# A change to a kernel

A Trainium2 kernel in raw Bass. Each change is traced through the code before it is run; then its result is given, and at the end why.

## The inputs

From the reference program:

~~~python
kernel_name = 'mk_conv_attn_hybrid_d2_conv_nchw384_bd3b13'
~~~

The reference program's inputs, by name, type and shape:

~~~text
x: float32 [8, 384, 32, 32]
L0_conv_norm_w: float32 [384]
L0_conv_in_proj_w: float32 [768, 384]
L0_conv_conv1d_w: float32 [384, 4]
L0_conv_conv1d_b: float32 [384]
L0_conv_x_proj_w: float32 [56, 384]
L0_conv_dt_proj_w: float32 [384, 24]
L0_conv_dt_proj_b: float32 [384]
L0_conv_A_log: float32 [384, 16]
L0_conv_D_param: float32 [384]
L0_conv_out_proj_w: float32 [384, 384]
L0_conv_scale_mod: float32 [1]
L0_conv_dw_w: float32 [384, 3, 3]
L0_conv_dw_b: float32 [384]
L0_conv_res_scale: float32 [1]
L1_attn_Wq: float32 [384, 384]
L1_attn_bq: float32 [384]
L1_attn_Wk: float32 [384, 384]
L1_attn_bk: float32 [384]
L1_attn_Wv: float32 [384, 384]
L1_attn_bv: float32 [384]
L1_attn_Wo: float32 [384, 384]
L1_attn_bo: float32 [384]
L1_ffn_c_fc_1: float32 [1536, 32]
L1_ffn_c_fc_2: float32 [1, 12]
L1_ffn_c_proj_1: float32 [32, 1536]
L1_ffn_c_proj_2: float32 [12, 1]
~~~

## The kernel

This version passes the check below. Parts that the changes do not touch are left out, as marked.

~~~python
from contextlib import ExitStack
import concourse.bass as bass
from concourse import mybir
F32 = mybir.dt.float32
BF16 = mybir.dt.bfloat16
ALU = mybir.AluOpType
ACT = mybir.ActivationFunctionType
AX = mybir.AxisListType.X
NB, C, HH, WW = 8, 384, 32, 32
L = HH * WW
KT = C // 128
HALF = L // 2
NS = 16
NTAP = 4
RANK = 24
NH, DH = 6, 64
QT = L // 128
FF = 1536
NF = FF // 128
KI = 32
WP = WW + 2
UP = L + 2 * (NTAP - 1)
ROWS = 2 * NS * KT
DROWS = NS * KT
VK = KT - 1
NG2 = 2 * NS
NHB = 5
YIN = 16 * 2 * NS
LAG = 2
(V_NW, V_CB, V_DTB, V_D, V_DWB, V_BQ, V_BK, V_BV, V_BO) = range(9)
V_CW, V_DW, V_A = 9, 13, 22
NV = V_A + NS
GROUPS = []
for _h in range(0, NH, 2):
    for _g in (_h, _h + 1):
        GROUPS += [[(_g, QT - 1, 0)]] + [[(_g, i, 0), (_g, QT - 2 - i, 128 * (i + 1))] for i in range(QT // 2 - 1)]
    GROUPS.append([(_h, QT // 2 - 1, 0), (_h + 1, QT // 2 - 1, HALF)])
NG = len(GROUPS)
NPJ = 20
FGRP = 3
NFG = NF // FGRP
ITEMS = (
    [("step_bc", 0, 0.5)] + [("step_in", k, 0.5) for k in range(KT)]
    + [("step_log", 0, 1.0)] + [("step_sum", k, 0.4) for k in range(KT)]
    + [("ln_mean", 0, 0.8), ("ln_var", 0, 0.9), ("ln_scale", 0, 0.765)]
    + [("proj", t, (0.75, 0.75, 0.75, 0.75)[t // 6]) for t in range(NPJ)]
    + [x for p in range(NG + 1) for x in (("scores", p, 0.9), ("values", p, 0.9))]
    + [("ctx_t", g, 0.4) for g in range(6)]
    + [("wo", t, 0.75) for t in range(6)]
    + [("ln_mean", 1, 0.8), ("ln_var", 1, 0.9), ("ln_scale", 1, 0.9), ("mlp_in", 0, 1.395)]
    + [x for c in range(2) for x in [("mlp", c * (NFG + 1) + q, 1.6 if q < NFG else 1.6) for q in range(NFG + 1)]
       + [("mlp_out", c, 0.7)]]
    + [("next_square", 0, 0.8), ("next_mean", 0, 1.0), ("next_norm", 0, 1.0)]
)
def slots():
    total = sum(w for _, _, w in ITEMS)
    out, at = [[] for _ in range(ROWS)], 0.0
    for kind, n, w in ITEMS:
        out[min(ROWS - 1, int(at * ROWS / total))].append((kind, n))
        at += w
    return out
SLOTS = slots()
NEXT = ("next_square", "next_mean", "next_norm")
CROWDED = [n for n in range(1, NG + 1) if any({("values", n - 1), ("scores", n)} <= set(row) for row in SLOTS)]
STEP = ("step_bc", "step_in", "step_log", "step_sum")
ALONE = [(kind, n) for kind, n, _ in ITEMS if kind not in NEXT + STEP]
def beside(r, layer1, more):
    return [(kind, n) for kind, n in SLOTS[r] if kind in STEP or layer1 and (more or kind not in NEXT)]
def hybrid_block(nc, x, chan, scal, k128, k32, w_in, w_x, w_dt, w_out, wq, wk, wv, wo, fc1, fc2, pr1, pr2, kept, bc_rows, out):
    with ExitStack() as ctx:
        def sb(name, shape, dt=F32):
            return ctx.enter_context(nc.sbuf_tensor(name, shape, dt))
        def sem(name):
            return ctx.enter_context(nc.semaphore(name))
# ... lines 75 to 81 left out
        xp_w = sb("xp_w", [128, KT, 56])
        w_qp, w_ko, v_w = (sb(n, [128, KT, C]) for n in ("w_qp", "w_ko", "v_w"))
        q_w, op_w = w_qp, w_qp
        k_w, o_w = w_ko, w_ko
        fc_bf = sb("fc_bf", [128, FF], BF16)
        mixed = sb("mixed", [128, C])
# ... lines 88 to 105 left out
        fc_raw, fc_part = (t[:, 0:2, :].rearrange("p k t -> p (k t)")[:, 0:FF] for t in (zs, y))
        early = du_f[:, 0, 0:256]
        xa = sb("xa", [128, KT, L])
        xn_area = sb("xn_area", [128, KT * L])
# ... lines 110 to 115 left out
        def tiled(area):
            return area[:, 0:KT * L].rearrange("p (k t) -> p k t", k=KT)
        ip_w = xn_area[:, 0:KT * 2 * C].rearrange("p (k e) -> p k e", k=KT)
        xnp = area0[:, :].rearrange("p (k h w) -> p k h w", k=KT, h=HH + 2)
        up = area1[:, :].rearrange("p (k t) -> p k t", k=KT)
        uc_f = tiled(area2)
        xnext, xsq, rstd = tiled(area2), tiled(area1), prob
        gate = du_f
        soft = [[hb[0], hb[1], hb[2]], [tiled(area1)[:, k, :] for k in range(KT)]]
        uc = [uc_f, uc_b]
        du = [du_f, uc_b]
        xn1, xn2 = tiled(xn_area), tiled(area1)
        sq_of = [tiled(area0), tiled(area2)]
        lnx_of = [xn1, xn2]
        qT, kT, ctxT = tiled(area0), tiled(area1), tiled(area0)
        vtok = area2[:, :].rearrange("p (j c) -> p j c", j=QT)
        ctxk = xn_area[:, :].rearrange("p (j c) -> p j c", j=QT)
        hid = area0[:, 0:2 * FGRP * HALF].rearrange("p (s f t) -> p s f t", s=2, f=FGRP)
        pBC = [ctx.enter_context(nc.psum_tensor(f"pBC{i}", [128, L], F32)) for i in range(2)]
        pW = ctx.enter_context(nc.psum_tensor("pW", [128, 4, HALF], F32))
        bc_raw = [pt[64 * d:64 * d + 32, :] for d in range(2)]
        pS = pW[:, 0:2, :].rearrange("p b t -> p (b t)")
        pT = pW[:, 2:4, :].rearrange("p b t -> p (b t)")
        dt_bank = [pBC[0], pBC[1], pS, pT, pS, pT]
        consts_in, prep_act, prep_dve, prep_pe, prep_pool, fc_split = (
            sem(n) for n in ("consts_in", "prep_act", "prep_dve", "prep_pe", "prep_pool", "fc_split"))
        x_in, xn_in, win_in, out_dma, kept_out, kept_in = (
            sem(n) for n in ("x_in", "xn_in", "win_in", "out_dma", "kept_out", "kept_in"))
        pad_zero, sq_ready, ms_ready, ms_log, rstd_ready, xn_ready, ip_ready, ip_evac = (
            sem(n) for n in ("pad_zero", "sq_ready", "ms_ready", "ms_log", "rstd_ready", "xn_ready", "ip_ready",
                             "ip_evac"))
        dw_step, dwt_ready, dwp_step, sig_ready, loc_ready, xres_ready, cv_step, uc_ready = (
            sem(n) for n in ("dw_step", "dwt_ready", "dwp_step", "sig_ready", "loc_ready", "xres_ready",
                             "cv_step", "uc_ready"))
        xd_ready, xd_evac, yd_ready = (sem(n) for n in ("xd_ready", "xd_evac", "yd_ready"))
        dt_ready, relu_done, sp_abs, sp_exp, sp_ready, delta_ready, du_ready = (
            sem(n) for n in ("dt_ready", "relu_done", "sp_abs", "sp_exp", "sp_ready", "delta_ready", "du_ready"))
        da_ready, m1_done, scan_done, m2_done = (
            sem(n) for n in ("da_ready", "m1_done", "scan_done", "m2_done"))
        y_in = [sem(f"y_in{k}") for k in range(KT)]
        bc_out = [sem(f"bc_out{d}") for d in range(2)]
        b_in = [sem(f"b_in{i}") for i in range(2)]
        c_in = [sem(f"c_in{i}") for i in range(2)]
        q_in, k_in, op_in, o_in = (sem(n) for n in ("q_in", "k_in", "op_in", "o_in"))
        yz_ready, op_ready, xa_ready = (sem(n) for n in ("yz_ready", "op_ready", "xa_ready"))
        ln_mean, ln_xc, ln_sq, ln_var, ln_log, ln_rs, ln_xn, ln_xp = (
            sem(n) for n in ("ln_mean", "ln_xc", "ln_sq", "ln_var", "ln_log", "ln_rs", "ln_xn", "ln_xp"))
        pj_ready, pj_evac, s_ready, nmax_ready, p_ready, tr_ready, pt_ready, pv_done, rinv_ready, ctx_ready = (
            sem(n) for n in ("pj_ready", "pj_evac", "s_ready", "nmax_ready", "p_ready", "tr_ready", "pt_ready",
                             "pv_done", "rinv_ready", "ctx_ready"))
        ct_ready, ct_evac, wo_ready, wo_add = (sem(n) for n in ("ct_ready", "ct_evac", "wo_ready", "wo_add"))
        xr_ready, xr_step, fc_ready, h_ready, r_done, r_evac, fo_ready, x2_ready = (
            sem(n) for n in ("xr_ready", "xr_step", "fc_ready", "h_ready", "r_done", "r_evac", "fo_ready",
                             "x2_ready"))
        LOG_EXP = "natural_log_exp_and_others"
        def at(per, b, n):
            v = b * per + n
            return max(v, 0) if isinstance(v, int) else v
        def alone(b):
            return isinstance(b, int) and b == NB
        def scores_bank(b, n):
            return pBC[0] if alone(b) and n % 2 else pS
        def prob_bank(b, half):
            return pBC[1][:, half * HALF:(half + 1) * HALF] if alone(b) else pW[:, 2 + half, :]
        def latest(b):
            return min(b, NB - 1) if isinstance(b, int) else b
        def samples(eng, iteration):
            iteration(0, True, False, True)
            with eng.Fori(1, NB - 1) as b:
                iteration(b, True, True, True)
            iteration(NB - 1, True, True, False)
            iteration(NB, False, True, False)
        def rows():
            return [(r, r // DROWS, r % DROWS // KT, r % KT) for r in range(ROWS)]
        def flow(d, ap):
            return ap if d == 0 else ap[:, ::-1]
        block = ctx.enter_context(nc.Block())
        @block.sync
        def _(sp):
            def load_next(b):
                sp.dma_start(xnext, x[b].rearrange("(k p) t -> p k t", p=128)).then_inc(xn_in, 16)
            sp.dma_start(ip_w, w_in.rearrange("(k p) e -> p k e", p=128)).then_inc(win_in, 16)
            load_next(0)
            for dst, src in ((vec[:, :, :], chan.rearrange("(k p) v -> p k v", p=128)),
                             (consts[:, :], k128[:, 0:256]), (early[:, :], k128[:, 256:512]),
                             (small[0:1, 0:2], scal[:, :]),
                             (prob[0:KI, 0:2 * C], k32[:, :]),
                             (small[0:12, 2:3], fc2[:, :]),
                             (small[0:12, 3:4], pr2[:, :]),
                             (xp_w[:, :, :], w_x.rearrange("(k p) e -> p k e", p=128)),
                             (dt_w[0], w_dt[:, :]), (dt_w[1], w_dt[:, :]),
                             (v_w[:, :, :], wv.rearrange("(k p) e -> p k e", p=128)),
                             (fc_raw[0:KI, :], fc1[:, :]), (fc_raw[KI:2 * KI, :], fc1[:, :]),
                             (fc_raw[2 * KI:3 * KI, :], fc1[:, :]), (fc_raw[3 * KI:4 * KI, :], fc1[:, :]),
                             (pr_w[:, :, :], pr1.rearrange("(f p) i -> p f i", p=128))):
                sp.dma_start(dst, src).then_inc(consts_in, 16)
            def load_weight(dst, src, landed):
                sp.dma_start(dst[:, :, :], src.rearrange("(k p) e -> p k e", p=128)).then_inc(landed, 16)
            load_weight(op_w, w_out, op_in)
            load_weight(k_w, wk, k_in)
            def store_rows(b, d):
                sp.wait_ge(xd_evac, at(4, b, 2 * d + 2))
                sp.dma_start(bc_rows[d], bc_raw[d]).then_inc(bc_out[d], 16)
            def load_rows(b, g):
                d, n, s = g // NS, g % NS, g % 2
                sp.wait_ge(m1_done, at(ROWS, b, KT * (g - 1)))
                if g in (0, NS):
                    sp.wait_ge(bc_out[d], at(16, b, 16))
                sp.dma_start(b_row[s][:, :], bc_rows[d, n:n + 1, :].broadcast_to([128, L])).then_inc(b_in[s], 16)
                sp.wait_ge(m2_done, at(ROWS, b, KT * (g - 1)))
                sp.dma_start(c_row[s][:, :], bc_rows[d, NS + n:NS + n + 1, :].broadcast_to([128, L]))\
                  .then_inc(c_in[s], 16)
            def beside_rows(kind, n, b, more):
                a = b - 1
                if (kind, n) == ("proj", 5):
                    sp.wait_ge(pj_ready, at(NPJ, a, 6))
                    if not alone(b):
                        load_weight(op_w, w_out, op_in)
                elif (kind, n) == ("proj", 11):
                    sp.wait_ge(pj_ready, at(NPJ, a, 12))
                    load_weight(o_w, wo, o_in)
                elif (kind, n) == ("ctx_t", 5) and more:
                    sp.wait_ge(ct_evac, at(6, a, 6))
                    sp.dma_start(ip_w, w_in.rearrange("(k p) e -> p k e", p=128)).then_inc(win_in, 16)
                elif (kind, n) == ("wo", 5) and not alone(b):
                    sp.wait_ge(wo_ready, at(6, a, 6))
                    load_weight(k_w, wk, k_in)
                elif (kind, n) == ("ln_var", 1) and more:
                    sp.wait_ge(ln_var, at(4, a, 4))
                    load_next(b + 1)
                elif (kind, n) == ("mlp_out", 1):
                    sp.wait_ge(x2_ready, at(2, a, 2))
                    sp.dma_start(out[a].rearrange("(k p) t -> p k t", p=128), xa[:, :, :]).then_inc(out_dma, 16)
            def iteration(b, layer0, layer1, more):
                if layer0:
# ... lines 251 to 256 left out
                    sp.dma_start(kept.rearrange("(k p) t -> p k t", p=128), xres[:, :, :]).then_inc(kept_out, 16)
                    if more and not layer1:
                        sp.wait_ge(du_ready, at(6, b, 3))
                        load_next(b + 1)
# ... lines 261 to 270 left out
                    sp.wait_ge(op_ready, at(6, b, 6))
                    load_weight(q_w, wq, q_in)
                else:
                    for kind, n in ALONE:
                        beside_rows(kind, n, b, more)
            for b in range(NB + 1):
                iteration(b, b < NB, b > 0, b < NB - 1)
            sp.wait_ge(out_dma, 16 * NB)
            sp.wait_ge(win_in, 16 * (NB - 1))
            sp.wait_ge(xn_in, 16 * NB)
            sp.wait_ge(x_in, 16 * NB)
            sp.wait_ge(kept_out, 16 * NB)
            sp.wait_ge(kept_in, 16 * NB)
            sp.wait_ge(q_in, 16 * NB)
            sp.wait_ge(k_in, 16 * NB)
            sp.wait_ge(op_in, 16 * NB)
            sp.wait_ge(o_in, 16 * NB)
        NCONST = 16 * 16
        @block.tensor
        def _(pe):
            pe.wait_ge(consts_in, NCONST)
            rep = prob[0:12, C:2 * C]
            for k in range(KT):
                pe.matmul(pW[:, 0, k:k + 1], rep[:, 128 * k:128 * k + 128], small[0:12, 2:3], start=True, stop=True)
            pe.matmul(pW[0:KI, 1, 0:C], small[0:12, 3:4].broadcast_to([12, KI]), rep, start=True, stop=True)
            pe.wait_ge(prep_pool, 1)
            pe.matmul(pW[:, 2, 0:2], small[0:1, 32:33].broadcast_to([1, 128]), small[0:1, 0:2],
                      start=True, stop=True).then_inc(prep_pe, 1)
            pe.wait_ge(prep_dve, 1)
            def project(bank, w, cols, src, toks, done):
                for k in range(KT):
                    mm = pe.matmul(bank, w[:, k, cols], src[:, k, toks], start=(k == 0), stop=(k == KT - 1))
                mm.then_inc(done, 1)
            def in_project(b, part):
# ... lines 305 to 310 left out
                for t in range(6 * part, 6 * part + 6):
# ... lines 312 to 320 left out
                    mm.then_inc(ip_ready, 1)
            def average(bank, src, toks, done):
                for k in range(KT):
                    mm = pe.matmul(bank, ones_c, src[:, k, toks], start=(k == 0), stop=(k == KT - 1))
                mm.then_inc(done, 1)
            def step_size(b, d, k):
                g = KT * d + k
                pe.wait_ge(xd_evac, at(4, b, (1, 1, 2, 4, 4, 4)[g]))
                if g < 2:
                    pe.wait_ge(m2_done, at(ROWS, b, 0))
                if g >= 4:
                    pe.wait_ge(relu_done, at(6, b, g - 1))
                    pe.wait_ge(sp_abs, at(6, b, g - 1))
                for c in range(2):
                    mm = pe.matmul(dt_bank[g][:, c * HALF:(c + 1) * HALF], dt_w[d][:, 128 * k:128 * k + 128],
                                   dtr[d][:, c * HALF:(c + 1) * HALF], start=True, stop=True)
                mm.then_inc(dt_ready, 1)
            def scores(b, n):
                a, bank = b - 1, scores_bank(b, n)
                pe.wait_ge(pj_evac, at(NPJ, a, NPJ))
                if alone(b):
                    pe.wait_ge(m2_done, at(ROWS, a, ROWS))
                    if n >= 2:
                        pe.wait_ge(p_ready, at(NG, a, n - 1))
                elif n:
                    pe.wait_ge(p_ready, at(NG, a, n))
                for h, i, c0 in GROUPS[n]:
                    p0, end = DH * (h % 2), c0 + 128 * (i + 1)
                    q = qT[p0:p0 + DH, h // 2, 128 * i:128 * i + 128]
                    for lo, hi in ((c0, min(end, HALF)), (max(c0, HALF), end)):
                        if lo < hi:
                            pe.matmul(bank[:, lo:hi], q, kT[p0:p0 + DH, h // 2, lo - c0:hi - c0],
                                      start=True, stop=hi != end)
                    mm = pe.matmul(bank[:, end - 128:end], ident_bf[:, :], causal_bf[:, :], start=False, stop=True)
                mm.then_inc(s_ready, 1)
            def transpose_prob(b, g):
                a = b - 1
                pe.wait_ge(p_ready, at(NG, a, g + 1))
                for half in range(2):
                    if g:
                        pe.wait_ge(pt_ready, at(2 * NG, a, 2 * g - 1 + half))
                    if g and half and not alone(b):
                        pe.wait_ge(ctx_ready, at(NG, a, g))
                    for j in range(4):
                        mm = pe.transpose(prob_bank(b, half)[:, 128 * j:128 * j + 128],
                                          prob[:, half * HALF + 128 * j:half * HALF + 128 * j + 128], ident)
                    mm.then_inc(tr_ready, 1)
            def item(kind, n, b):
# ... lines 369 to 378 left out
                            pe.wait_ge(wo_add, at(6, a, 6))
                        average(pW[:, 2 * c, :], xa, slice(c * HALF, (c + 1) * HALF), ln_mean)
                elif kind == "ln_var":
                    for c in range(2):
                        pe.wait_ge(ln_sq, at(4, a, 2 * n + c + 1))
                        average(pW[:, 2 * c + 1, :], sq_of[n],
                                slice(c * HALF, (c + 1) * HALF), ln_var)
                elif kind == "proj":
                    if n == 0:
                        pe.wait_ge(q_in, at(16, a, 16))
                    elif n == 6:
                        pe.wait_ge(k_in, at(16, a, 16))
                    pe.wait_ge(ln_xn, at(2, a, 1))
                    pe.wait_ge(ln_xp, at(2, a, 1))
                    if n >= 4:
                        pe.wait_ge(pj_evac, at(NPJ, a, n - 3))
                    bank = pW[:, n % 4, :]
                    if n < 12:
                        m, c = n % 6 // 2, n % 2
                        project(bank, (q_w, k_w)[n // 6], slice(128 * m, 128 * m + 128), xn1,
                                slice(c * HALF, (c + 1) * HALF), pj_ready)
                    else:
                        j = n - 12
                        for k in range(KT):
                            mm = pe.matmul(bank[:, 0:C], xn1[:, k, 128 * j:128 * j + 128], v_w[:, k, :],
                                           start=(k == 0), stop=(k == KT - 1))
                        mm.then_inc(pj_ready, 1)
                elif kind == "scores" and alone(b):
                    if n:
                        transpose_prob(b, n - 1)
                    for m in ((0, 1) if n == 0 else (n + 1,)):
                        if m < NG:
                            scores(b, m)
                elif kind == "scores":
                    if n < NG:
                        scores(b, n)
                    if n:
                        transpose_prob(b, n - 1)
                elif kind == "values":
                    if n:
                        g = n - 1
                        pe.wait_ge(pt_ready, at(2 * NG, a, 2 * g + 2))
                        if alone(b):
                            pe.wait_ge(ctx_ready, at(NG, a, g))
                        for t, (h, i, c0) in enumerate(GROUPS[g]):
                            for j in range(i + 1):
                                mm = pe.matmul(pW[:, 3, DH * t:DH * t + DH], pt[:, c0 + 128 * j:c0 + 128 * j + 128],
                                               vtok[:, j, DH * h:DH * h + DH], start=(j == 0), stop=(j == i))
                        mm.then_inc(pv_done, 1)
                elif kind == "ctx_t":
                    m, c = n // 2, n % 2
                    pe.wait_ge(ctx_ready, at(NG, a, NG))
                    if n >= 4:
                        pe.wait_ge(ct_evac, at(6, a, n - 3))
# ... lines 433 to 436 left out
                elif kind == "wo":
                    m, c = n // 2, n % 2
                    if n == 0:
                        pe.wait_ge(o_in, at(16, a, 16))
                    pe.wait_ge(ct_evac, at(6, a, 6))
                    if n >= 4:
# ... lines 443 to 493 left out
            def iteration(b, layer0, layer1, more):
                if layer0:
# ... lines 496 to 517 left out
                    for t in range(6):
                        m, c = t // 2, t % 2
                        if t == 0:
                            pe.wait_ge(yz_ready, at(3, b, 3))
                            pe.wait_ge(op_in, at(16, b, 16))
                            pe.wait_ge(x2_ready, at(2, b, 0))
                            if more:
# ... lines 525 to 534 left out
        def _(act):
            act.wait_ge(consts_in, NCONST)
            act.wait_ge(prep_pool, 3)
            act.activation(vec[:, :, V_A:V_A + NS], vec[:, :, V_A:V_A + NS], ACT.Exp).then_inc(prep_act, 1)
            act.copy(ident_bf[:, :], ident)
            act.copy(causal_bf[:, :], early[:, 0:128]).then_inc(prep_act, 1)
            act.wait_ge(prep_dve, 1)
            def narrow_copies(b, d):
                act.wait_ge(xd_ready, at(2, b, d + 1))
                act.copy(dtr[d], pW[32:56, 2 * d:2 * d + 2, :].rearrange("p b t -> p (b t)")).then_inc(xd_evac, 1)
                act.copy(bc_raw[d], pW[0:32, 2 * d:2 * d + 2, :].rearrange("p b t -> p (b t)")).then_inc(xd_evac, 1)
            def soft_abs(b, d, k):
                if d == 0:
                    act.wait_ge(dwp_step, at(8, b, 8))
                    act.wait_ge(delta_ready, at(6, b, 0))
                else:
                    act.wait_ge(cv_step, at(24, b, 24))
                act.wait_ge(dt_ready, at(6, b, 3 * d + k + 1))
                act.activation(soft[d][k][:, :], dt_bank[KT * d + k][:, :], ACT.Abs,
                               bias=vec[:, k, V_DTB:V_DTB + 1]).then_inc(sp_abs, 1)
            def soft_exp(b, d, k):
                act.wait_ge(sp_abs, at(6, b, 3 * d + k + 1))
                act.activation(soft[d][k][:, :], soft[d][k][:, :], ACT.Exp, scale=-1.0).then_inc(sp_exp, 1)
            def soft_log(b, d, k):
                act.wait_ge(sp_exp, at(6, b, 3 * d + k + 1))
                act.activation(soft[d][k][:, :], soft[d][k][:, :], ACT.Ln, bias=1.0).then_inc(sp_ready, 1)
            def decay(b, r):
                d, k = r // DROWS, r % KT
                n = r % DROWS // KT
                act.wait_ge(m2_done, at(ROWS, b, r - 1))
                if r % DROWS < KT:
                    act.wait_ge(delta_ready, at(6, b, 3 * d + k + 1))
                act.activation(pBC[r % 2][:, :], delta[d][:, k, :], ACT.Exp,
                               scale=vec[:, k, V_A + n:V_A + n + 1]).then_inc(da_ready, 1)
            def tap(b, j):
                if j == 0:
                    act.wait_ge(xn_ready, at(3, b, 3))
                    act.wait_ge(m1_done, at(ROWS, b, 0))
                    for k in range(KT):
                        act.wait_ge(y_in[k], at(YIN, b, 0))
                if j > 2:
                    act.wait_ge(dwp_step, at(8, b, j - 2))
                win = xnp[:, VK, j // 3:j // 3 + HH, j % 3:j % 3 + WW]
                dst = gate[:, VK, :] if j == 0 else hb[j % 2][:, :]
                act.activation(dst.rearrange("p (h w) -> p h w", w=WW), win, ACT.Identity,
                               bias=vec[:, VK, V_DWB:V_DWB + 1] if j == 0 else 0.0,
                               scale=vec[:, VK, V_DW + j:V_DW + j + 1]).then_inc(dwt_ready, 1)
            def copy_u(b):
                for t in range(6):
                    m, c = t // 2, t % 2
                    act.wait_ge(ip_ready, at(12, b, t + 1))
                    act.wait_ge(pad_zero, at(6, b, 6))
                    act.copy(up[:, m, NTAP - 1 + c * HALF:NTAP - 1 + (c + 1) * HALF], pW[:, t % 4, :])\
                        .then_inc(ip_evac, 1)
                    if t >= 3:
                        tap(b, t - 3)
            def item(kind, n, b, early):
                a = b - 1
                if kind == "step_bc" and early:
                    narrow_copies(b, 1)
                elif kind == "step_in" and not early:
                    soft_abs(b, 1, n)
                    soft_exp(b, 1, n)
                    act.wait_ge(kept_out, at(16, b, 16))
                    act.activation(delta[1][:, n, :], dt_bank[KT + n][:, :], ACT.Relu,
                                   bias=vec[:, n, V_DTB:V_DTB + 1]).then_inc(relu_done, 1)
                elif kind == "step_log" and not early:
                    for k in range(KT):
                        soft_log(b, 1, k)
                elif kind == "ln_var" and early:
                    for c in range(2):
                        if n == 0:
# ... lines 607 to 609 left out
                        act.activation(sq_of[n][:, :, toks], lnx_of[n][:, :, toks], ACT.Square).then_inc(ln_sq, 1)
                elif kind == "ln_scale" and early:
                    if n == 0:
                        act.wait_ge(bc_out[0], at(16, latest(b), 16))
# ... lines 614 to 618 left out
                    for c in range(2):
                        act.wait_ge(ln_log, at(4, a, 2 * n + c + 1))
                        act.activation(prob[:, c * HALF:(c + 1) * HALF], prob[:, c * HALF:(c + 1) * HALF], ACT.Exp,
                                       scale=-0.5).then_inc(ln_rs, 1)
                elif kind == "proj" and not early:
                    act.wait_ge(pj_ready, at(NPJ, a, n + 1))
                    act.wait_ge(ln_var, at(4, a, 2))
                    bank = pW[:, n % 4, :]
                    if n < 12:
                        m, c = n % 6 // 2, n % 2
                        toks = slice(c * HALF, (c + 1) * HALF)
                        if n >= 6:
                            act.wait_ge(delta_ready, at(6, latest(b), 6))
                        if n < 6:
                            ev = act.activation(qT[:, m, toks], bank, ACT.Identity, bias=bq_s[:, m:m + 1], scale=0.125)
                        else:
                            ev = act.activation(kT[:, m, toks], bank, ACT.Identity, bias=vec[:, m, V_BK:V_BK + 1])
                    else:
                        ev = act.copy(vtok[:, n - 12, :], bank[:, 0:C])
                    ev.then_inc(pj_evac, 1)
                elif kind == "values" and early:
                    if n:
                        g = n - 1
                        for half in range(2):
                            act.wait_ge(tr_ready, at(2 * NG, a, 2 * g + half + 1))
                            if g:
                                act.wait_ge(pv_done, at(NG, a, g))
                            act.copy(pt[:, half * HALF:(half + 1) * HALF], prob_bank(b, half)).then_inc(pt_ready, 1)
                    if n < NG:
                        act.wait_ge(nmax_ready, at(NG, a, n + 1))
                        if n:
                            act.wait_ge(tr_ready, at(2 * NG, a, 2 * n))
                        else:
                            act.wait_ge(ln_xn, at(2, a, 1))
                            act.wait_ge(ln_xp, at(2, a, 1))
                        if n >= 2:
                            act.wait_ge(ctx_ready, at(NG, a, n - 1))
                        for t, (h, i, c0) in enumerate(GROUPS[n]):
                            st = 2 * (n % 2) + t
                            end = c0 + 128 * (i + 1)
                            ex = act.activation(prob[:, c0:end], scores_bank(b, n)[:, c0:end], ACT.Exp, bias=stat[:, 0, st:st + 1],
                                                accum_out=stat[:, 1, st:st + 1])
                        ex.then_inc(p_ready, 1)
                elif kind == "ctx_t" and not early:
                    m, c = n // 2, n % 2
                    act.wait_ge(ct_ready, at(6, a, n + 1))
                    act.activation(ctxT[:, m, c * HALF:(c + 1) * HALF], pW[:, n % 4, :], ACT.Identity,
                                   bias=vec[:, m, V_BV:V_BV + 1]).then_inc(ct_evac, 1)
                elif kind == "mlp_in" and not early:
                    act.wait_ge(xr_ready, at(2, a, 2))
                    act.wait_ge(pv_done, at(NG, a, NG))
                    act.copy(xr_a, pS).then_inc(xr_step, 1)
                elif kind == "mlp" and not early:
                    c, q = n // (NFG + 1), n % (NFG + 1)
                    g = c * NFG + q
                    if q < NFG:
# ... lines 675 to 677 left out
                        act.activation(hid[:, g % 2, :, :], pW[:, 0:FGRP, :], ACT.Gelu).then_inc(h_ready, 1)
                        if not alone(b):
                            act.preload_act_table_set(LOG_EXP)
                    else:
                        act.wait_ge(r_done, at(2 * NFG, a, g))
                        act.copy(rr[:, c * HALF:(c + 1) * HALF], pW[0:KI, 3, :]).then_inc(r_evac, 1)
                elif kind == "next_square" and early:
                    act.wait_ge(xn_in, at(16, b + 1, 16))
                    act.wait_ge(xr_ready, at(2, b, 0))
                    act.wait_ge(cv_step, at(24, b + 1, 0))
                    for k in range(KT):
                        act.activation(xsq[:, k, :], xnext[:, k, :], ACT.Square).then_inc(sq_ready, 1)
                elif kind == "next_mean" and not early:
                    act.wait_ge(ms_ready, at(2, b + 1, 2))
                    act.wait_ge(tr_ready, at(2 * NG, b, 0))
                    act.activation(rstd[:, :], pS, ACT.Ln, bias=eps6).then_inc(ms_log, 1)
                    act.wait_ge(ms_log, at(1, b + 1, 1))
# ... lines 695 to 747 left out
        def _(dve):
# ... lines 749 to 775 left out
            def relu(b, k):
                dve.wait_ge(sp_abs, at(6, b, k + 1))
                dve.wait_ge(da_ready, at(ROWS, b, 0))
                dve.tensor_scalar(delta[0][:, k, :], dt_bank[k][:, :], vec[:, k, V_DTB:V_DTB + 1], 0.0,
                                  ALU.add, ALU.max).then_inc(relu_done, 1)
            def soft_sum(b, d, k):
                dve.wait_ge(relu_done, at(6, b, 3 * d + k + 1))
                dve.wait_ge(sp_ready, at(6, b, 3 * d + k + 1))
                dve.tensor_tensor(delta[d][:, k, :], delta[d][:, k, :], soft[d][k][:, :], ALU.add)\
                   .then_inc(delta_ready, 1)
            def times_u(b, d, k):
                dve.wait_ge(delta_ready, at(6, b, 3 * d + k + 1))
                if d == 0:
                    dve.wait_ge(m1_done, at(ROWS, b, 0))
                    dve.wait_ge(xres_ready, at(3, b, 3))
                else:
                    dve.wait_ge(yd_ready, at(6, b, 6))
                dve.tensor_tensor(du[d][:, k, :], delta[d][:, k, :], uc[d][:, k, :], ALU.mult).then_inc(du_ready, 1)
            def depthwise(b, lo, hi):
                for step in range(lo, hi):
                    j, k = step // VK, step % VK
# ... lines 797 to 807 left out
            def finish(b, t):
                m, c = t // 2, t % 2
                toks = slice(c * HALF, (c + 1) * HALF)
                dve.wait_ge(op_ready, at(6, b, t + 1))
                dve.wait_ge(kept_in, at(16, b, 16))
                dve.wait_ge(out_dma, at(16, b, 0))
                dve.scalar_tensor_tensor(out=xa[:, m, toks], in0=pW[:, t % 4, :], scalar=g_col,
                                         in1=xres[:, m, toks], op0=ALU.mult, op1=ALU.add).then_inc(xa_ready, 1)
            def causal(b, lo, hi):
                for step in range(lo, hi):
                    d, j, k = step // 12, step % 12 // KT, step % KT
# ... lines 819 to 829 left out
            def skip(b, d):
                for k in range(KT):
                    dve.wait_ge(uc_ready, at(6, b, 3 * d + k + 1))
                    dcol = vec[:, k, V_D:V_D + 1]
                    if d == 0:
                        dve.wait_ge(op_ready, at(6, b, 0))
                        dve.tensor_scalar(y[:, k, :], uc[0][:, k, :], dcol, None, ALU.mult).then_inc(yd_ready, 1)
                    else:
                        dve.wait_ge(yd_ready, at(6, b, k + 1))
                        dve.scalar_tensor_tensor(out=y[:, k, :], in0=uc[1][:, k, :], scalar=dcol,
                                                 in1=y[:, k, :], op0=ALU.mult, op1=ALU.add).then_inc(yd_ready, 1)
            def scan_row(b, r, n, k, d):
                dve.wait_ge(da_ready, at(ROWS, b, r + 1))
                dve.wait_ge(m1_done, at(ROWS, b, r + 1))
                buf = pBC[r % 2][:, :]
                dve.tensor_tensor_scan(flow(d, buf), flow(d, buf), flow(d, hb[r % NHB][:, :]), 0.0,
                                       ALU.mult, ALU.add).then_inc(scan_done, 1)
            def output_row(b, r, n, k, d):
                g = NS * d + n
                if k == 0:
                    dve.wait_ge(c_in[g % 2], at(16 * NS, b, 16 * (g // 2 + 1)))
                dve.wait_ge(scan_done, at(ROWS, b, r + 1))
                dve.tensor_tensor(hb[r % NHB][:, :], pBC[r % 2][:, :], c_row[g % 2][:, :], ALU.mult)\
                   .then_inc(m2_done, 1)
            def item(kind, n, b, early):
                a = b - 1
                if kind == "step_sum" and not early:
# ... lines 857 to 873 left out
                elif kind == "values" and early and n < NG:
                    dve.wait_ge(s_ready, at(NG, a, n + 1))
                    if n >= 2:
                        dve.wait_ge(p_ready, at(NG, a, n - 1))
                    for t, (h, i, c0) in enumerate(GROUPS[n]):
                        st = 2 * (n % 2) + t
# ... lines 880 to 882 left out
                elif (kind == "scores" and early == (n not in CROWDED) and n >= 2
                      or kind == "values" and not early and n == NG):
                    g = n - 2 if kind == "scores" else n - 1
                    st, nt = 2 * (g % 2), len(GROUPS[g])
                    dve.wait_ge(p_ready, at(NG, a, g + 1))
                    dve.reciprocal(stat[:, 2, st:st + nt], stat[:, 1, st:st + nt]).then_inc(rinv_ready, 1)
                    dve.wait_ge(rinv_ready, at(NG, a, g + 1))
                    dve.wait_ge(pv_done, at(NG, a, g + 1))
                    for t, (h, i, c0) in enumerate(GROUPS[g]):
                        cx = dve.tensor_scalar(ctxk[:, i, DH * h:DH * h + DH], pW[:, 3, DH * t:DH * t + DH],
# ... lines 893 to 909 left out
                elif kind == "mlp_out" and not early:
# ... lines 911 to 913 left out
                    dve.tensor_tensor(xa[:, :, toks], xa[:, :, toks], pW[:, 0:3, :], ALU.add).then_inc(x2_ready, 1)
                elif kind == "next_norm" and early:
                    dve.wait_ge(r_done, at(2 * NFG, b, 0))
                    dve.wait_ge(ms_ready, at(2, b + 1, 2))
# ... lines 918 to 928 left out
            def iteration(b, layer0, layer1, more):
                if layer0:
# ... lines 931 to 933 left out
                    for t in range(6):
                        if not (isinstance(b, int) and b == 0):
                            finish(b - 1, t)
                        if t == 0:
# ... lines 938 to 955 left out
                    for r, d, n, k in rows():
# ... lines 957 to 960 left out
                        for kind, i in beside(r, layer1, more):
                            item(kind, i, b, False)
                    if more and not layer1:
                        item("next_norm", 0, b, True)
                    if not more:
                        for t in range(6):
                            finish(b, t)
                else:
                    for kind, i in ALONE:
                        item(kind, i, b, True)
                        item(kind, i, b, False)
            samples(dve, iteration)
        @block.gpsimd
        def _(pool):
            pool.memset(small[0:1, 32:33], 1.0).then_inc(prep_pool, 1)
            pool.memset(narrow[:, :], 0.0).then_inc(prep_pool, 1)
            pool.memset(stat[:, :, :], 0.0).then_inc(prep_pool, 1)
            def item(kind, n, b):
                a = b - 1
                if kind == "ln_scale":
                    toks = slice(HALF, L)
                    pool.wait_ge(ln_rs, at(4, a, 2 * n + 2))
                    pool.tensor_tensor(lnx_of[n][:, :, toks], lnx_of[n][:, :, toks],
                                       prob[:, toks].unsqueeze(1).broadcast_to([128, KT, HALF]), ALU.mult)\
                        .then_inc(ln_xp, 1)
            def input_row(b, r, n, k, d):
                g = NS * d + n
                if k == 0:
                    pool.wait_ge(b_in[g % 2], at(16 * NS, b, 16 * (g // 2 + 1)))
                if n == 0:
                    pool.wait_ge(du_ready, at(6, b, 3 * d + k + 1))
                if r >= NHB:
                    pool.wait_ge(y_in[(r - NHB) % KT], at(YIN, b, 16 * ((r - NHB) // KT + 1)))
                pool.tensor_tensor(hb[r % NHB][:, :], du[d][:, k, :], b_row[g % 2][:, :], ALU.mult)\
                    .then_inc(m1_done, 1)
            def sum_row(b, r):
                k = r % KT
                pool.wait_ge(m2_done, at(ROWS, b, r + 1))
                if r < KT:
                    pool.wait_ge(yd_ready, at(6, b, 6))
                else:
                    pool.wait_ge(y_in[k], at(YIN, b, 16 * (r // KT)))
                pool.dma_start(y[:, k, :], hb[r % NHB][:, :], accum_op=ALU.add).then_inc(y_in[k], 16)
            def iteration(b, layer0, layer1, more):
                if layer0:
                    for j in range(1, 9):
                        pool.wait_ge(dwt_ready, at(9, b, j + 1))
                        pool.wait_ge(dwp_step, at(8, b, j - 1))
                        pool.tensor_tensor(gate[:, VK, :], gate[:, VK, :], hb[j % 2][:, :], ALU.add)\
                            .then_inc(dwp_step, 1)
                    for k in range(KT):
                        pool.wait_ge(loc_ready, at(3, b, k + 1))
                        pool.wait_ge(x_in, at(16, b, 16))
                        pool.tensor_tensor(xres[:, k, :], xres[:, k, :], gate[:, k, :], ALU.add).then_inc(xres_ready, 1)
                    for r, d, n, k in rows():
                        for kind, i in beside(r, layer1, more):
                            item(kind, i, b)
                        input_row(b, r, n, k, d)
                        if r >= LAG:
                            sum_row(b, r - LAG)
                    for r in range(ROWS - LAG, ROWS):
                        sum_row(b, r)
                    for k in range(KT):
                        pool.wait_ge(y_in[k], at(YIN, b, YIN))
                        pool.wait_ge(ip_evac, at(12, b, 12))
                        pool.tensor_tensor(y[:, k, :], y[:, k, :], zs[:, k, :], ALU.mult).then_inc(yz_ready, 1)
                else:
                    for kind, i in ALONE:
                        item(kind, i, b)
            for b in range(NB + 1):
                iteration(b, b < NB, b > 0, b < NB - 1)
def constants():
    import numpy as np
# ... lines 1034 to 1037 left out
    c[0:96, 384:416] = np.tile(np.eye(32), (3, 1))
# ... lines 1039 to 1045 left out
def kernel(**inputs):
# ... lines 1047 to 1050 left out
    at = {n[8:]: np.asarray(v) for n, v in inputs.items() if n.startswith("L1_attn_")}
# ... lines 1052 to 1072 left out
    for name, a in arrays.items():
        a = np.ascontiguousarray(a)
        feed[f"in_{name}"] = a
        args.append(nc.dram_tensor(f"in_{name}", a.shape, mybir.dt.from_np(a.dtype), kind="ExternalInput").ap())
    out = nc.dram_tensor("out_x", (NB, C, L), F32, kind="ExternalOutput").ap()
    kept = nc.dram_tensor("kept_residual", (C, L), F32, kind="Internal").ap()
    bc_rows = nc.dram_tensor("bc_rows", (2, 2 * NS, L), F32, kind="Internal").ap()
# ... lines 1080 to 1083 left out
~~~

## The check

Each version is built for the chip and then run in the instruction-level simulator with its race detector on. The run must end, and the outputs must be finite and agree with the reference within bounds. A version can fail by a data race, a semaphore race, a deadlock, NaN or inf, wrong values, a read of memory that it has not written, or a refusal by the build. The simulator fills memory that was never written with NaN and refuses most reads of bytes that still belong to an earlier tile. The race detector takes semaphore waits and drains, with what follows from them, as order. Queue order serves between TensorE's matmuls and transposes, except in the row-tile case below; on another engine it does not order a compute instruction's write after an earlier compute instruction's read, whatever the distance. It also counts as data races, when nothing orders them, two engines on one PSUM bank and 32-partition quadrant, reads included; two matmuls from different row tiles of one tiling mode into one bank and quadrant; and two Pool instructions in which different Q7 cores both read or both write the same 16 partitions, the cores being counted from each operand's start partition. A wait on an engine's compute instruction covers its earlier compute instructions. Most reads of SBUF or PSUM bytes last written under another tensor's name are refused, padding included.

## Change 1, to the kernel above

~~~diff
--- before.py
+++ after.py
@@ -34,7 +34,10 @@
 for _h in range(0, NH, 2):
     for _g in (_h, _h + 1):
         GROUPS += [[(_g, QT - 1, 0)]] + [[(_g, i, 0), (_g, QT - 2 - i, 128 * (i + 1))] for i in range(QT // 2 - 1)]
-    GROUPS.append([(_h, QT // 2 - 1, 0), (_h + 1, QT // 2 - 1, HALF)])
+        if _g == _h:
+            GROUPS.append([(_h, QT // 2 - 1, 0), (_h + 1, QT // 2 - 1, HALF)])
+FIRST = [min(n for n, grp in enumerate(GROUPS) if any(h == g[0] for g in grp)) for h in range(NH)]
+LAST = [max(n for n, grp in enumerate(GROUPS) if any(h == g[0] for g in grp)) for h in range(NH)]
 NG = len(GROUPS)
 NPJ = 20
 FGRP = 3
@@ -127,6 +130,7 @@
         xn1, xn2 = tiled(xn_area), tiled(area1)
         sq_of = [tiled(area0), tiled(area2)]
         lnx_of = [xn1, xn2]
+        q_pad = [t[:, :, :].rearrange("p k c -> p (k c)")[:, 0:L] for t in (w_ko, v_w)]
         qT, kT, ctxT = tiled(area0), tiled(area1), tiled(area0)
         vtok = area2[:, :].rearrange("p (j c) -> p j c", j=QT)
         ctxk = xn_area[:, :].rearrange("p (j c) -> p j c", j=QT)
@@ -156,7 +160,8 @@
         bc_out = [sem(f"bc_out{d}") for d in range(2)]
         b_in = [sem(f"b_in{i}") for i in range(2)]
         c_in = [sem(f"c_in{i}") for i in range(2)]
-        q_in, k_in, op_in, o_in = (sem(n) for n in ("q_in", "k_in", "op_in", "o_in"))
+        q_in, k_in, v_in, op_in, o_in = (sem(n) for n in ("q_in", "k_in", "v_in", "op_in", "o_in"))
+        pad_e, pad_o, qp_ready = (sem(n) for n in ("pad_e", "pad_o", "qp_ready"))
         yz_ready, op_ready, xa_ready = (sem(n) for n in ("yz_ready", "op_ready", "xa_ready"))
         ln_mean, ln_xc, ln_sq, ln_var, ln_log, ln_rs, ln_xn, ln_xp = (
             sem(n) for n in ("ln_mean", "ln_xc", "ln_sq", "ln_var", "ln_log", "ln_rs", "ln_xn", "ln_xp"))
@@ -204,7 +209,6 @@
                              (small[0:12, 3:4], pr2[:, :]),
                              (xp_w[:, :, :], w_x.rearrange("(k p) e -> p k e", p=128)),
                              (dt_w[0], w_dt[:, :]), (dt_w[1], w_dt[:, :]),
-                             (v_w[:, :, :], wv.rearrange("(k p) e -> p k e", p=128)),
                              (fc_raw[0:KI, :], fc1[:, :]), (fc_raw[KI:2 * KI, :], fc1[:, :]),
                              (fc_raw[2 * KI:3 * KI, :], fc1[:, :]), (fc_raw[3 * KI:4 * KI, :], fc1[:, :]),
                              (pr_w[:, :, :], pr1.rearrange("(f p) i -> p f i", p=128))):
@@ -213,6 +217,7 @@
                 sp.dma_start(dst[:, :, :], src.rearrange("(k p) e -> p k e", p=128)).then_inc(landed, 16)
             load_weight(op_w, w_out, op_in)
             load_weight(k_w, wk, k_in)
+            load_weight(v_w, wv, v_in)
             def store_rows(b, d):
                 sp.wait_ge(xd_evac, at(4, b, 2 * d + 2))
                 sp.dma_start(bc_rows[d], bc_raw[d]).then_inc(bc_out[d], 16)
@@ -231,9 +236,12 @@
                     sp.wait_ge(pj_ready, at(NPJ, a, 6))
                     if not alone(b):
                         load_weight(op_w, w_out, op_in)
-                elif (kind, n) == ("proj", 11):
-                    sp.wait_ge(pj_ready, at(NPJ, a, 12))
+                elif (kind, n) == ("scores", LAST[NH - 2] + 2):
+                    sp.wait_ge(s_ready, at(NG, a, LAST[NH - 2] + 1))
                     load_weight(o_w, wo, o_in)
+                elif (kind, n) == ("ctx_t", 0) and not alone(b):
+                    sp.wait_ge(s_ready, at(NG, a, NG))
+                    load_weight(v_w, wv, v_in)
                 elif (kind, n) == ("ctx_t", 5) and more:
                     sp.wait_ge(ct_evac, at(6, a, 6))
                     sp.dma_start(ip_w, w_in.rearrange("(k p) e -> p k e", p=128)).then_inc(win_in, 16)
@@ -283,9 +291,10 @@
             sp.wait_ge(kept_in, 16 * NB)
             sp.wait_ge(q_in, 16 * NB)
             sp.wait_ge(k_in, 16 * NB)
+            sp.wait_ge(v_in, 16 * NB)
             sp.wait_ge(op_in, 16 * NB)
             sp.wait_ge(o_in, 16 * NB)
-        NCONST = 16 * 16
+        NCONST = 16 * 15
         @block.tensor
         def _(pe):
             pe.wait_ge(consts_in, NCONST)
@@ -345,11 +354,13 @@
                 elif n:
                     pe.wait_ge(p_ready, at(NG, a, n))
                 for h, i, c0 in GROUPS[n]:
-                    p0, end = DH * (h % 2), c0 + 128 * (i + 1)
-                    q = qT[p0:p0 + DH, h // 2, 128 * i:128 * i + 128]
+                    end = c0 + 128 * (i + 1)
+                    if n == FIRST[h]:
+                        pe.wait_ge(qp_ready, at(NH, a, h + 1))
+                    q = q_pad[h % 2][:, 128 * i:128 * i + 128]
                     for lo, hi in ((c0, min(end, HALF)), (max(c0, HALF), end)):
                         if lo < hi:
-                            pe.matmul(bank[:, lo:hi], q, kT[p0:p0 + DH, h // 2, lo - c0:hi - c0],
+                            pe.matmul(bank[:, lo:hi], q, kT[:, h // 2, lo - c0:hi - c0],
                                       start=True, stop=hi != end)
                     mm = pe.matmul(bank[:, end - 128:end], ident_bf[:, :], causal_bf[:, :], start=False, stop=True)
                 mm.then_inc(s_ready, 1)
@@ -388,6 +399,8 @@
                         pe.wait_ge(q_in, at(16, a, 16))
                     elif n == 6:
                         pe.wait_ge(k_in, at(16, a, 16))
+                    elif n == 12:
+                        pe.wait_ge(v_in, at(16, a, 16))
                     pe.wait_ge(ln_xn, at(2, a, 1))
                     pe.wait_ge(ln_xp, at(2, a, 1))
                     if n >= 4:
@@ -588,6 +601,13 @@
                         .then_inc(ip_evac, 1)
                     if t >= 3:
                         tap(b, t - 3)
+            def pad_query(b, h):
+                a, p0 = b - 1, DH * (h % 2)
+                act.wait_ge(pad_o if h % 2 else pad_e, at(1, a, 1))
+                act.wait_ge(pj_evac, at(NPJ, a, NPJ))
+                if h >= 2:
+                    act.wait_ge(s_ready, at(NG, a, LAST[h - 2] + 1))
+                act.copy(q_pad[h % 2][p0:p0 + DH, :], qT[p0:p0 + DH, h // 2, :]).then_inc(qp_ready, 1)
             def item(kind, n, b, early):
                 a = b - 1
                 if kind == "step_bc" and early:
@@ -636,6 +656,10 @@
                     else:
                         ev = act.copy(vtok[:, n - 12, :], bank[:, 0:C])
                     ev.then_inc(pj_evac, 1)
+                elif kind == "scores" and early:
+                    for h in range(NH):
+                        if n == (max(0, FIRST[h] - 2) if h < 2 else LAST[h - 2] + 1):
+                            pad_query(b, h)
                 elif kind == "values" and early:
                     if n:
                         g = n - 1
@@ -977,7 +1001,13 @@
             pool.memset(stat[:, :, :], 0.0).then_inc(prep_pool, 1)
             def item(kind, n, b):
                 a = b - 1
-                if kind == "ln_scale":
+                if (kind, n) == ("proj", 14):
+                    pool.wait_ge(pj_ready, at(NPJ, a, 12))
+                    pool.memset(q_pad[0], 0.0).then_inc(pad_e, 1)
+                elif (kind, n) == ("scores", 0):
+                    pool.wait_ge(pj_ready, at(NPJ, a, NPJ))
+                    pool.memset(q_pad[1], 0.0).then_inc(pad_o, 1)
+                elif kind == "ln_scale":
                     toks = slice(HALF, L)
                     pool.wait_ge(ln_rs, at(4, a, 2 * n + 2))
                     pool.tensor_tensor(lnx_of[n][:, :, toks], lnx_of[n][:, :, toks],
~~~

### Trace

1. The diff, hunk by hunk.
- GROUPS: the shared group moves between the two heads of a pair. FIRST and LAST are added.
- `q_pad`: 1024-column views of `w_ko` and `v_w`.
- Semaphores `v_in`, `pad_e`, `pad_o`, `qp_ready` are added.
- Sync: `v_w` leaves the constants list and loads on `v_in`. The `o_w` load moves from proj 11 to scores 24. A `v_w` reload appears at ctx_t 0. A final `v_in` wait is added.
- NCONST becomes 16*15.
- PE: scores read `q_pad` and all 128 partitions of `kT`, with a `qp_ready` wait. proj 12 waits for `v_in`.
- ACT: `pad_query`, called from early scores items.
- Pool: two memsets, at proj 14 and scores 0.

2. Groups by hand. Head 0 has n=0..3, shared is 4, head 1 has 5..8. Then come 9..12, 13, 14..17, and 18..21, 22, 23..26, so NG stays 27. FIRST = 0,4,9,13,18,22 and LAST = 4,8,13,17,22,26. Every group still spans 1024 columns: 1024 alone, 128(i+1)+128(7-i) for the pairs, 512+512 shared. So the transposes read only written `prob` columns. The stat slots and the p_ready, ctx_ready and pv_done waits depend on n and on `GROUPS[g]`, not on which head is in the group.

3. Constants. The old list holds vec, consts, early, small, prob, two small, xp_w, two dt_w, v_w, four fc_raw and pr_w, which is 16. Without v_w it is 15, and 16*15 agrees. Part of the DVE preparation is left out, so a use of `v_w` there cannot be judged. The printed reader is proj n>=12, which now has `pe.wait_ge(v_in, at(16, a, 16))`.

4. Counts on `v_in`. One initial load plus b=1..7 (`not alone(b)`) gives 8 loads, 16*NB. Sample a needs 16a+16: at b=1 the initial load, at b=2 the value 32 from ctx_t 0 of b=1. Can two loads be in flight on this semaphore? The reload waits for `s_ready` at NG, and PE passed the v_in wait before those scores, so the earlier load has landed.

5. Buffer `w_ko`. The last reads of `k_w` are proj 6..11. The Pool memset waits for `pj_ready` 12, which comes from the last matmul of proj 11, and PE had waited for `k_in`. `pad_query(0)` waits `pad_e`, then writes partitions 0..63; 64..127 stay zero. `load_weight(o_w...)` waits s_ready 23, meaning scores 22, the last with head 4. PE had waited `qp_ready` 5 there, so the ACT copies and the memset are covered too. wo 0 waits `o_in`, and the wk reload still follows wo_ready 6.

6. Buffer `v_w`. The memset waits for `pj_ready` NPJ, so all v projections have been read. ACT writes partitions 64..127. The reload follows s_ready 27, whose PE history holds qp_ready 6. Both views are slices of the same named tensors, and 1024 of 1152 columns fit.

7. Could scores 0 hang on ACT against itself? `pad_query(0)` runs early in its row and waits `pj_evac` 20, while proj 19 is evacuated late in its row. Item weights: 4.2 + 2.465 + 15 + 50.4 + 2.4 + 4.5 + 3.995 + 17.4 + 2.8 = 103.16, factor 96/103.16 = 0.9306. proj 19 starts at 20.915, giving 19.46, row 19. scores 0 starts at 21.665, giving 20.16, row 20. The rows differ, so the wait is met. In the ALONE loop late proj 19 precedes early scores 0. ACT's own row loop is partly left out; the printed early/late items are read this way.

8. Pool waits. proj 14 lies at 17.165, row 15. It waits for proj 11 on PE, which needs pj_evac 8, from ACT's proj 7, late in row 11 behind decay 12, which needs m2_done 11. Pool has issued input rows to 14 by then. scores 0 in row 20 waits for proj 19, which needs pj_evac 16 from proj 15, late in row 16 behind decay 17; decay 17 needs m2_done 16. Pool is past that, so neither wait closes a cycle.

9. `pad_query` trips: n = 0, 2, 5, 9, 14, 18 for heads 0..5, so `qp_ready` rises in head order. Head 1 needs `pad_o`, set in row 20; scores 2 is at 25.265, row 23. Head 2 at n=5 waits s_ready 5; ACT's preceding values 4 already needed nmax_ready 5, which follows scores 4. Head 3 at n=9 waits s_ready 9, likewise through values 8. Head 5 at 18 waits s_ready 18. PE needs them at n = 0, 4, 9, 13, 18, 22, or one item earlier when alone (3, 8, 12, 17, 21), each after the ACT item. Head 0 alone: PE at item 0 waits for ACT's item 0, which needs only earlier items.

10. Overwriting a pad still in use? Head 2 overwrites after s_ready 5, and scores 5..8 read `q_pad[1]` only. In group 22 head 4 reads pad 0 and head 5 pad 1, and `qp_ready` 6 is awaited by the second entry. Head 4 (s_ready 14) and head 5 (s_ready 18) follow the same form.

11. ACT writes `ctxT` over `qT`, which ACT itself now reads, and queue order does not cover that write. It waits `ct_ready`; PE had waited `qp_ready` 6 before scores 22 and counts ct_ready later. Ordered. ACT reading its own `qT` writes is covered by `act.wait_ge(pj_evac, at(NPJ, a, NPJ))`.

12. Values. Zero rows of the pad meet finite `kT` rows of the other head, already evacuated under pj_evac 20, so the sum is the same 64-term product. Operands both start at partition 0 with K=128, removing row tiles. The Trainium skill's PSUM page says a first_mm clears bits for its bank and quadrants, not data. Within a bank the first segment's causal matmul comes before the next segment's start, so no open group loses its bits.

13. Sync order. scores 24 is at 64.865, row 60, and waits for scores 22 of row 57. ctx_t 0 is at 72.065, row 67, and waits for scores 26 of row 63. Those scores depend on ACT's values items in earlier rows, whose data rows have been loaded. In the last pass only `o_w` loads.

14. Operands. Pool memsets SBUF only, from partition 0. ACT copies keep their partitions (0 or 64). The printed semaphores number about 92 with the four new ones, below the 256 on the core, of which some are reserved.

15. Weighing: no fault follows from the printed lines. The riskiest access is the reuse of `w_ko` and `v_w` as query pads, closed by the `pj_ready` waits in front and the `s_ready` waits before reloading. The nearest hang, scores 0 on ACT, is closed by rows 19 and 20 differing. The forecast is a pass, with the unseen row loops and DVE preparation as the residual risk.

Verdict before the run: it passes the check (chance of passing: 87 in 100).

### Result

The version passed the check. It also gave the right result on a Trainium2 chip.

## Why change 1 passed

A near version failed with a data race:

~~~text
RaceCondition: Serialization hazard (Pool instruction with Q7 core 4 writing SBUF partitions 64-79 then Pool instruction with Q7 core 0 writing SBUF partitions 64-79): the earlier instruction is Pool instruction #253 and engine Pool is only synchronized with Pool instructions through #249 when the current instruction issues; two Q7 cores both reading, or both writing, the same 16 SBUF partitions at the same time can corrupt data and hang the Pool engine (seen on trn2 hardware). Make the Pool engine wait for the earlier instruction's completion before it issues the current one.
Earlier instruction:
[cut]
~~~

From that version to this one:

~~~diff
--- before.py
+++ after.py
@@ -1004,8 +1004,8 @@
                 if (kind, n) == ("proj", 14):
                     pool.wait_ge(pj_ready, at(NPJ, a, 12))
-                    pool.memset(q_pad[0][DH:2 * DH, :], 0.0).then_inc(pad_e, 1)
+                    pool.memset(q_pad[0], 0.0).then_inc(pad_e, 1)
                 elif (kind, n) == ("scores", 0):
                     pool.wait_ge(pj_ready, at(NPJ, a, NPJ))
-                    pool.memset(q_pad[1][0:DH, :], 0.0).then_inc(pad_o, 1)
+                    pool.memset(q_pad[1], 0.0).then_inc(pad_o, 1)
                 elif kind == "ln_scale":
                     toks = slice(HALF, L)
~~~

The easiest place to break was the Pool memset of the even pad. `q_pad[0]` needs zeros only in partitions 64 to 127, and the near version wrote just those with `q_pad[0][DH:2 * DH, :]`. The rule, stated in the check and borne out by the message, is that Q7 cores are counted from the operand's start partition. With start 64, core 0 writes 64-79. A neighbouring full-width Pool instruction starts at 0, so its core 4 writes 64-79. The message reports exactly "core 4 ... then ... core 0", with Pool synchronized only through #249 while the earlier one is #253. That instruction is not named. It is likely an `input_row` multiply into `hb`, a full-width write just before the item.

`pool.memset(q_pad[0], 0.0)` starts at 0, so each core keeps its own 16 partitions, as in its full-width neighbours, and no wait is needed. The old `q_pad[1][0:DH, :]` already started at 0; whether it alone would pass is not run.

The wider memsets now also cover the half that ACT fills. `act.wait_ge(pad_o if h % 2 else pad_e, at(1, a, 1))` keeps the copy after them, and the `pj_ready` waits of 12 and `NPJ` keep them after the weight reads.

The trace in hindsight. The factor 96/103.16, rows 19 and 20 for proj 19 and scores 0, the pad items 0, 2, 5, 9, 14, 18, and 92 printed semaphores all hold. Steps 5 to 10 close the buffer reuse and the waits. Step 14 notes that the memsets run "from partition 0", the deciding fact, but does not tie it to the Q7 core count, and step 15 ranks the weight reuse as riskiest instead. Steps 3 and 7 rested on left-out DVE preparation and ACT row code; the pass settles those doubts for this version.

To carry over. When a change adds a Pool compute instruction among full-width ones, check its operand's start partition: starting at 64, its core 0 shares partitions 64-79 with a neighbour's core 4 and, where both read or both write them, needs a completion wait or an explicit drain, while a full-width operand from partition 0 needs none for this collision.
